# A change to a kernel

A Trainium2 kernel in Tile for eight cores. Each change is traced through the code before it is run; then its result is given, and at the end why.

## The inputs

From the reference program:

~~~python
kernel_name = 'mk_prb_d2_jaxref_r8_97765e'
~~~

The reference program's inputs, by name, type and shape, before any split over the cores:

~~~text
L0_attn_x: bfloat16 [4, 1024, 128]
L0_attn_wq: bfloat16 [128, 128]
L0_attn_aq: bfloat16 [16, 128]
L0_attn_bq: bfloat16 [128, 16]
L0_attn_wk: bfloat16 [128, 128]
L0_attn_ak: bfloat16 [16, 128]
L0_attn_bk: bfloat16 [128, 16]
L0_attn_wv: bfloat16 [128, 128]
L0_attn_av: bfloat16 [16, 128]
L0_attn_bv: bfloat16 [128, 16]
L0_attn_wo: bfloat16 [128, 128]
L0_attn_ao: bfloat16 [16, 128]
L0_attn_bo: bfloat16 [128, 16]
L0_ffn_Wr: bfloat16 [128, 8]
L0_ffn_W1: bfloat16 [8, 128, 512]
L0_ffn_W2: bfloat16 [8, 512, 128]
L0_ffn_W3: bfloat16 [8, 128, 512]
L1_attn_W: bfloat16 [768, 128]
L1_attn_b: bfloat16 [768]
L1_attn_Wd: bfloat16 [128, 256]
L1_ffn_gate_w: bfloat16 [128, 8]
L1_ffn_gate_b: bfloat16 [8]
L1_ffn_w1: bfloat16 [8, 128, 512]
L1_ffn_b1: bfloat16 [8, 512]
L1_ffn_w2: bfloat16 [8, 512, 128]
L1_ffn_b2: bfloat16 [8, 128]
~~~

## The kernel

This version passes the check below.

~~~python
import concourse.bass as bass
from concourse import mybir
from concourse.masks import make_identity
AF = mybir.ActivationFunctionType
ALU = mybir.AluOpType
BF = mybir.dt.bfloat16
F32 = mybir.dt.float32
U32 = mybir.dt.uint32
AX = mybir.AxisListType
ET = mybir.EngineType
GROUPS = [
    [(0, 0, 512)],
    [(1, 0, 448), (7, 448, 64)],
    [(2, 0, 384), (6, 384, 128)],
    [(3, 0, 320), (5, 320, 192)],
    [(4, 0, 256)],
]
def input_shard_spec():
    return {"L0_attn_x": (("core_a", "core_b"), None, None)}
def kernel(tc, ins, outs):
    nc = tc.nc
    V, S, G, T = nc.vector, nc.scalar, nc.gpsimd, nc.tensor
    with tc.sbuf_pool(name="cst", bufs=1) as cst, tc.sbuf_pool(name="wk", bufs=2) as wk:
        _body(tc, nc, V, S, G, T, cst, wk, ins, outs)
def _body(tc, nc, V, S, G, T, cst, wk, ins, outs):
    ins = {k: v[tuple(slice(None) for _ in v.shape)] for k, v in ins.items()}
    def sb(name, shape, dt=F32):
        return cst.tile(list(shape), dt, name=name)
    ld = nc.sync.dma_start
    x_all = sb("x_all", [128, 8, 128], BF)
    w4 = sb("w4", [128, 4, 128], BF)
    a4 = sb("a4", [16, 4, 128], BF)
    b4 = sb("b4", [128, 4, 16], BF)
    wr_b = sb("wr_b", [128, 2, 8], BF)
    W1 = sb("W1", [128, 8, 512], BF)
    W3 = sb("W3", [128, 8, 512], BF)
    W2 = sb("W2", [128, 8, 4, 128], BF)
    U1 = sb("U1", [128, 8, 512], BF)
    U2 = sb("U2", [128, 8, 4, 128], BF)
    x_src = ins["L0_attn_x"].rearrange("b (m h q c) d -> (b h) m q (c d)", h=2, q=16, c=4)
    for h in range(2):
        [nc.scalar, nc.sync][h].dma_start(out=x_all[:, 4 * h:4 * h + 4, :].rearrange("p c d -> p (c d)"), in_=x_src[h])
    def ld_w(i):
        n = "kqvo"[i]
        ld(out=w4[:, i, :], in_=ins["L0_attn_w" + n])
        ld(out=b4[:, i, :], in_=ins["L0_attn_b" + n])
        ld(out=a4[:, i, :], in_=ins["L0_attn_a" + n])
    def ld_w13(e, n):
        ld(out=W1[:, e:e + n], in_=ins["L0_ffn_W1"][e:e + n].rearrange("e d f -> d e f"))
        ld(out=W3[:, e:e + n], in_=ins["L0_ffn_W3"][e:e + n].rearrange("e d f -> d e f"))
    ld_w(0)
    ld_w(1)
    ld_w(2)
    ld(out=wr_b[:, 0, :], in_=ins["L0_ffn_Wr"])
    ld_w13(0, 2)
    ld_w(3)
    ld(out=W2[:, 0:4], in_=ins["L0_ffn_W2"][0:4].rearrange("e (p b) d -> p e b d", b=4))
    ld_w13(2, 2)
    ld(out=wr_b[:, 1, :], in_=ins["L1_ffn_gate_w"])
    wg = sb("wg", [128, 6, 128], BF)
    ld(out=wg[:], in_=ins["L1_attn_W"].rearrange("(k p) d -> p k d", p=128))
    wd = sb("wd", [128, 256], BF)
    ld(out=wd[:], in_=ins["L1_attn_Wd"])
    gb_b = sb("gb_b", [128, 8], BF)
    ld(out=gb_b[:], in_=ins["L1_ffn_gate_b"].unsqueeze(0).partition_broadcast(128).rearrange("p o e -> p (o e)"))
    b2_b = sb("b2_b", [16, 128], BF)
    for k in range(2):
        ld(out=b2_b[8 * k:8 * k + 8], in_=ins["L1_ffn_b2"])
    bg_b = sb("bg_b", [128, 6], BF)
    ld(out=bg_b[:], in_=ins["L1_attn_b"].rearrange("(k p) -> p k", p=128))
    b1_b = sb("b1_b", [128, 8, 4], BF)
    ld(out=b1_b[:], in_=ins["L1_ffn_b1"].rearrange("e (p b) -> p e b", b=4))
    ld_w13(4, 4)
    ld(out=W2[:, 4:8], in_=ins["L0_ffn_W2"][4:8].rearrange("e (p b) d -> p e b d", b=4))
    vaug = sb("vaug", [128, 8, 4, 4, 32], BF)
    id_f = sb("id_f", [128, 128])
    make_identity(nc, id_f[:])
    id_b = sb("id_b", [128, 128], BF)
    G.tensor_copy(id_b[:], id_f[:])
    msk2 = sb("msk2", [128, 2, 64], BF)
    G.memset(msk2[:], 1.0)
    G.affine_select(out=msk2[:], in_=msk2[:], pattern=[[64, 2], [1, 64]], compare_op=ALU.is_ge, fill=0.0, base=0, channel_multiplier=-1)
    iota8 = sb("iota8", [128, 8])
    G.iota(iota8[:], pattern=[[1, 8]], base=0, channel_multiplier=0, allow_small_or_imprecise_dtypes=True)
    ones_f = sb("ones_f", [128, 1])
    G.memset(ones_f[:], 1.0)
    perm = sb("perm", [128, 2, 128], BF)
    kmask = sb("kmask", [128, 4])
    msk = sb("msk", [128, 1, 64], BF)
    C = sb("C", [128, 2, 17])
    def ln_rs(mv, rs):
        V.tensor_scalar(out=rs, in0=mv, scalar1=1e-5, scalar2=None, op0=ALU.add)
        S.activation(rs, rs, AF.Ln)
        S.activation(rs, rs, AF.Exp, scale=-0.5)
    def ln_apply(eng, out, x, m, r):
        eng.tensor_scalar(out=out, in0=x, scalar1=m, scalar2=r, op0=ALU.subtract, op1=ALU.mult)
    def router(lg, x32, wr, name, bias=None, eps=False, use_tanh=False):
        l = sb(name + "l", [128, 4, 8])
        if bias is None:
            V.tensor_copy(l[:], lg[:])
        else:
            V.tensor_tensor(out=l[:], in0=lg[:], in1=bias.unsqueeze(1).broadcast_to([128, 4, 8]), op=ALU.add)
        mx = sb(name + "mx", [128, 4, 8])
        ix = sb(name + "ix", [128, 4, 8], U32)
        for c in range(4):
            V.max(out=mx[:, c, :], in_=l[:, c, :])
        ex = sb(name + "ex", [128, 4, 8])
        V.tensor_tensor(out=ex[:], in0=mx[:], in1=mx[:, :, 0:1].broadcast_to([128, 4, 8]), op=ALU.subtract)
        for c in range(4):
            V.max_index(out=ix[:, c, :], in_max=mx[:, c, :], in_values=l[:, c, :])
        ixf = sb(name + "ixf", [128, 4, 2])
        V.tensor_copy(ixf[:], ix[:, :, 0:2])
        cb = sb(name + "cb", [128, 4, 8])
        cb2 = sb(name + "cb2", [128, 4, 8])
        io = iota8[:].unsqueeze(1).broadcast_to([128, 4, 8])
        for k, t in ((0, cb), (1, cb2)):
            V.tensor_tensor(out=t[:], in0=io, in1=ixf[:, :, k:k + 1].broadcast_to([128, 4, 8]), op=ALU.is_equal)
        yield
        if use_tanh:
            S.activation(ex[:], ex[:], AF.Tanh, scale=0.5)
        else:
            S.activation(ex[:], ex[:], AF.Exp)
        yield
        if use_tanh:
            om = sb(name + "om", [128, 4, 8])
            V.tensor_scalar(out=om[:], in0=ex[:], scalar1=-1.0, scalar2=1.0, op0=ALU.mult, op1=ALU.add)
            V.reciprocal(om[:], om[:])
            V.scalar_tensor_tensor(out=ex[:], in0=ex[:], scalar=1.0, in1=om[:], op0=ALU.add, op1=ALU.mult)
        den = sb(name + "den", [128, 4, 1])
        V.tensor_tensor(out=den[:], in0=ex[:, :, 0:1], in1=ex[:, :, 1:2], op=ALU.add)
        if eps:
            sm = sb(name + "sm", [128, 4, 1])
            V.reduce_sum(out=sm[:], in_=ex[:], axis=AX.X)
            V.scalar_tensor_tensor(out=den[:], in0=sm[:], scalar=1e-9, in1=den[:], op0=ALU.mult, op1=ALU.add)
        V.reciprocal(den[:], den[:])
        w = sb(name + "w", [128, 4, 2])
        V.tensor_tensor(out=w[:], in0=ex[:, :, 0:2], in1=den[:].broadcast_to([128, 4, 2]), op=ALU.mult)
        for k, t in ((0, cb), (1, cb2)):
            V.tensor_tensor(out=t[:], in0=t[:], in1=w[:, :, k:k + 1].broadcast_to([128, 4, 8]), op=ALU.mult)
        V.tensor_tensor(out=cb[:], in0=cb[:], in1=cb2[:], op=ALU.add)
        yield cb
    cbd = nc.dram_tensor("cbd", [8, 512], F32)
    with tc.manual_schedule(engines={ET.Activation, ET.PE, ET.DVE, ET.Pool, ET.SP}):
        pid_v = V.partition_id()
        h_v = pid_v % 2
        h_t = T.partition_id() % 2
        V.reduce_sum(out=kmask[:], in_=id_f[:].rearrange("p (i j d) -> p j i d", j=4, d=8), axis=AX.XY)
        V.tensor_copy(msk[:], msk2[:, bass.ds(h_v, 1), :])
        for j in range(4):
            o = 16 * (j % 2) + 8
            G.memset(vaug[:, :, j, :, o:o + 8], 1.0)
            G.memset(vaug[:, :, j, :, 24 - o:40 - o], 0.0)
        G.memset(perm[:], 0.0)
        for k in range(2):
            G.tensor_copy(perm[:, k, :].rearrange("p (i jj r) -> p i jj r", jj=2, r=16)[:, :, :, 0:8], id_b[:].rearrange("p (i k jj d) -> p k i jj d", k=2, jj=2, d=8)[:, k])
        S.preload_act_table_set("natural_log_exp_and_others")
        with tc.psum_pool(name="ps", bufs=1) as ps:
            def bank(name, shape=(128, 512), dt=F32):
                return ps.tile(list(shape), dt, name=name, tag="hg", bufs=3)
            p4 = tc.psum_pool(name="p4", bufs=1)
            p4t = p4.__enter__()
            def bank2(name, shape=(128, 512), dt=F32):
                return p1t.tile(list(shape), dt, name=name, tag="y", bufs=4)
            def bankc(name, shape=(128, 512), dt=F32):
                return ps.tile(list(shape), dt, name=name, tag="cy")
            wmt = [bankc("wm")]
            def warm(n):
                for _ in range(n):
                    T.matmul(wmt[0][:, 0:128], lhsT=id_b[:], rhs=id_b[:], start=True, stop=True)
            bT = sb("bT", [16, 4, 128], BF)
            WT = sb("WT", [128, 4, 128], BF)
            fold_t = []
            def fold_a(lo, hi, ev):
                bt = bank("bt", (16, 4, 128), BF)
                fold_t.append(bt)
                for i in range(lo, hi):
                    T.transpose(bt[:, i, :], b4[:, i, :], id_b[:])
                ev(bT[:, lo:hi], bt[:, lo:hi])
            def fold_b(lo, hi, ev):
                wt = bank("wt", (128, 4, 128))
                for i in range(lo, hi):
                    T.matmul(wt[:, i, :], lhsT=w4[:, i, :], rhs=id_b[:], start=True, stop=False)
                    T.matmul(wt[:, i, :], lhsT=a4[:, i, :], rhs=bT[:, i, :], start=False, stop=True)
                ev(WT[:, lo:hi], wt[:, lo:hi])
            def s_16th(o, i):
                S.activation(o, i, AF.Copy, scale=1.0 / 16)
            def v_16th(o, i):
                V.tensor_scalar(out=o, in0=i, scalar1=1.0 / 16, scalar2=None, op0=ALU.mult)
            st = sb("st", [128, 8, 6])
            mva = sb("mva", [128, 8, 2])
            rsa = sb("rsa", [128, 8, 1])
            nmr = sb("nmr", [128, 8, 1])
            xna = sb("xna", [128, 8, 128], BF)
            xaT = sb("xaT", [128, 2, 512], BF)
            warm(16)
            fold_a(0, 2, lambda o, i: None)
            for h in range(2):
                lo, hi = 4 * h, 4 * h + 4
                for c in range(lo, hi):
                    V.bn_stats(out=st[:, c, :], in_=x_all[:, c, :])
                for c in range(lo, hi):
                    V.bn_aggr(out=mva[:, c, :], in_=st[:, c, :])
                ln_rs(mva[:, lo:hi, 1:2], rsa[:, lo:hi])
                if h == 0:
                    s_16th(bT[:, 0:2], fold_t[0][:, 0:2])
            V.scalar_tensor_tensor(out=nmr[:, 0:2], in0=mva[:, 0:2, 0:1], scalar=-1.0, in1=rsa[:, 0:2], op0=ALU.mult, op1=ALU.mult)
            for c in range(2):
                S.activation(xna[:, c, :], x_all[:, c, :], AF.Identity, bias=nmr[:, c, :], scale=rsa[:, c, :])
            warm(3)
            fold_b(0, 2, S.copy)
            warm(14)
            S.preload_act_table_set("exp_and_others")
            for c in range(2, 8):
                ln_apply(V, xna[:, c, :], x_all[:, c, :], mva[:, c, 0:1], rsa[:, c, :])
            for h in range(2):
                pta = bank("pta", (128, 4, 128), BF)
                for c in range(4):
                    T.transpose(pta[:, c, :], xna[:, 4 * h + c, :], id_b[:])
                V.tensor_copy(xaT[:, h, :].rearrange("d (p c) -> d c p", c=4), pta[:])
                warm(3)
            xo16 = sb("xo16", [128, 512], BF)
            KT = sb("KT", [128, 1024], BF)
            KTm = sb("KTm", [128, 4, 1024], BF)
            def kview(t, h):
                return t.rearrange("d (m h r) -> d m h r", h=2, r=64)[:, :, h, :]
            pks = []
            for h in range(2):
                pk = bank("pk")
                T.matmul(pk[:], lhsT=WT[:, 0, :], rhs=xaT[:, h, :], start=True, stop=True)
                pks.append(pk[:].rearrange("d (m r) -> d m r", r=64))
            pq = bank("pq")
            T.matmul(pq[:].unsqueeze(1), lhsT=WT[:, 1, :], rhs=xaT[:, bass.ds(h_t, 1), :], start=True, stop=True)
            QT = sb("QT", [128, 512], BF)
            V.tensor_scalar(out=kview(KTm[:, 0, :], 0), in0=pks[0], scalar1=kmask[:, 0:1], scalar2=None, op0=ALU.mult)
            S.activation(kview(KTm[:, 0, :], 1), pks[1], AF.Copy, scale=kmask[:, 0:1])
            V.tensor_copy(QT[:], pq[:])
            V.tensor_copy(kview(KT[:], 0), pks[0])
            V.tensor_copy(kview(KT[:], 1), pks[1])
            V.tensor_copy(xo16[:].unsqueeze(1), xaT[:, bass.ds(h_v, 1), :])
            xoc16 = sb("xoc16", [128, 4, 128], BF)
            xoc = xoc16[:].rearrange("d c p -> d (c p)")
            warm(6)
            steps = [(j, gi) for j in range(4) for gi in range(5)]
            NS = len(steps)
            sct, Pt, cur = {}, {}, {}
            def score(s):
                j, gi = steps[s]
                sc = p4t.tile([128, 4, 512], F32, name="scr", tag="sc")
                for kb, off, n in GROUPS[gi]:
                    for i in range(4):
                        T.matmul(sc[:, i, off:off + n], lhsT=KTm[32 * i:32 * i + 32, j, 128 * kb:128 * kb + 128], rhs=QT[32 * i:32 * i + 32, 512 - n:512], start=True, stop=True)
                sct[s] = sc
            def expo(s):
                j, gi = steps[s]
                P = Pt[(j, gi)] = wk.tile([128, 4, 512], BF, name="P", tag="P", bufs=6)
                wid = GROUPS[gi][-1][1] + GROUPS[gi][-1][2]
                S.activation(P[:, :, 0:wid], sct.pop(s)[:, :, 0:wid], AF.Exp, bias=-25.0, scale=1.0 / 8.0 ** 0.5)
                eng = V if s == NS - 1 else G
                for kb, off, n in GROUPS[gi]:
                    eng.tensor_tensor(out=P[:, :, off:off + 64], in0=P[:, :, off:off + 64], in1=msk[:].broadcast_to([128, 4, 64]), op=ALU.mult)
            cds = []
            def pv_group(q):
                j, gi = divmod(q, 5)
                P = Pt.pop((j, gi))
                first, last = gi == 0 and j != 1, gi == 4 and j != 0
                if first:
                    cur["ctx"] = bankc("ctx")
                ctx = cur["ctx"]
                for kb, off, n in GROUPS[gi]:
                    for i in range(4):
                        T.matmul(ctx[32 * i:32 * i + 32, 512 - n:512], lhsT=vaug[:, kb, j, i, :], rhs=P[:, i, off:off + n], start=first, stop=last, skip_group_check=True)
                if last and j < 3:
                    cd = sb("cd%d" % (j // 2), [128, 512])
                    V.tensor_copy(cd[:], ctx[:])
                    cds.append(cd)
                elif last:
                    V.tensor_tensor(out=cds[1][:], in0=cds[1][:], in1=ctx[:], op=ALU.add)
            hts, acs, xcs, cBs = {}, {}, {}, {}
            def xc_load(e):
                cBs[e] = wk.tile([128, 512], F32, name="cB", tag="cB", bufs=4)
                nc.sync.dma_start(out=cBs[e][:], in_=cbd[e:e + 1, :].partition_broadcast(128).rearrange("p o l -> p (o l)"))
            def xc(e):
                xcs[e] = sb("xc%d" % e, [128, 512], BF)
                G.tensor_tensor(out=xcs[e][:], in0=xo32[:].rearrange("d c p -> d (c p)"), in1=cBs.pop(e)[:], op=ALU.mult)
                if e + 4 < 8:
                    xc_load(e + 4)
            def ffn_ph(b):
                e, f = divmod(b, 4)
                ph = bank("ph")
                T.matmul(ph[:], lhsT=W1[:, e, f::4], rhs=xoc, start=True, stop=True)
                hts[b] = ph
            def ffn_t(b):
                t = wk.tile([128, 512], F32, name="t", tag="f32", bufs=3)
                S.activation(t[:], hts[b][:], AF.Tanh, scale=0.5)
                hts[b] = (t, hts[b])
            def ffn_u(b):
                t, ph = hts[b]
                u = wk.tile([128, 512], F32, name="u", tag="uu", bufs=8)
                V.scalar_tensor_tensor(out=u[:], in0=t[:], scalar=1.0, in1=ph[:], op0=ALU.add, op1=ALU.mult)
                hts[b] = u
            def ffn_pg(b):
                e, f = divmod(b, 4)
                pg = bank("pg")
                T.matmul(pg[:], lhsT=W3[:, e, f::4], rhs=xcs[e][:], start=True, stop=True)
                ac = wk.tile([128, 512], BF, name="ac", tag="ac", bufs=18)
                V.tensor_tensor(out=ac[:], in0=hts.pop(b)[:], in1=pg[:], op=ALU.mult)
                acs[b] = ac
            def ffn_y(b, y, first, last):
                e, f = divmod(b, 4)
                ac = acs.pop(b)
                for c in range(4):
                    T.matmul(y[:, c, :], lhsT=ac[:, 128 * c:128 * c + 128], rhs=W2[:, e, f, :], start=first and c == 0, stop=last and c == 3, skip_group_check=True)
            x_own = sb("x_own", [128, 4, 128], BF)
            mvo = sb("mvo", [128, 4, 1])
            rso = sb("rso", [128, 4, 1])
            xn = sb("xn", [128, 4, 128])
            xo32 = sb("xo32", [128, 4, 128])
            wr = sb("wr", [128, 2, 8])
            WgT = sb("WgT", [128, 6, 128], BF)
            WdT = sb("WdT", [128, 2, 128], BF)
            Wo = sb("Wo", [128, 2, 128], BF)
            y_sb = sb("y_sb", [128, 4, 128])
            cns, st8 = [], {}
            def own():
                V.tensor_copy(x_own[:], x_all[:, bass.ds(4 * h_v, 4), :])
                V.tensor_copy(mvo[:], mva[:, bass.ds(4 * h_v, 4), 0:1])
                V.tensor_copy(rso[:], rsa[:, bass.ds(4 * h_v, 4), :])
                for c in range(4):
                    ln_apply(V, xn[:, c, :], x_own[:, c, :], mvo[:, c, :], rso[:, c, :])
                V.tensor_copy(wr[:], wr_b[:])
                V.tensor_copy(xoc16[:], xo16[:].rearrange("d (p c) -> d c p", c=4))
            def own_T():
                pt = bank("pt", (128, 4, 128))
                for c in range(4):
                    T.transpose(pt[:, c, :], xn[:, c, :], id_f[:])
                V.tensor_copy(xo32[:], pt[:])
            def values(n):
                pv = bank("pv", (128, 4, 128))
                for k in range(4):
                    kb = 4 * n + k
                    for h in range(2):
                        T.matmul(pv[64 * h:64 * h + 64, k, :], lhsT=xaT[:, h, 64 * kb:64 * kb + 64], rhs=WT[:, 2, :], start=True, stop=True)
                pvr = pv[:].rearrange("p k (i j d) -> p k i j d", j=4, d=8)
                for j in range(4):
                    o = 16 * (j % 2)
                    V.tensor_copy(vaug[:, 4 * n:4 * n + 4, j, :, o:o + 8], pvr[:, :, :, j, :])
            def ktm(j):
                (V if j == 1 else G).tensor_scalar(out=KTm[:, j, :], in0=KT[:], scalar1=kmask[:, j:j + 1], scalar2=None, op0=ALU.mult)
            def logits0(lo, hi):
                if lo == 0:
                    st8["lg"] = bank("lgt", (128, 4, 8))
                for c in range(lo, hi):
                    T.matmul(st8["lg"][:, c, :], lhsT=xo32[:, c, :], rhs=wr[:, 0, :], start=True, stop=True)
                if hi == 4:
                    st8["r"] = router(st8["lg"], xo32, wr[:, 0, :], "r0")
                    next(st8["r"])
            def load_u():
                for e in range(0, 8, 4):
                    ld(out=U1[:, e:e + 4], in_=ins["L1_ffn_w1"][e:e + 4].rearrange("e d f -> d e f"))
                    ld(out=U2[:, e:e + 4], in_=ins["L1_ffn_w2"][e:e + 4].rearrange("e (p b) d -> p e b d", b=4))
            def router_act():
                next(st8["r"])
            def router_end():
                st8["cb"] = next(st8["r"])
            def combine_bcast():
                cbT_p = bank("cbT_p", (8, 4, 128))
                for c in range(4):
                    T.transpose(cbT_p[:, c, :], st8["cb"][:, c, :], id_f[:])
                cbT0 = sb("cbT0", [8, 4, 128])
                V.tensor_scalar(out=cbT0[:], in0=cbT_p[:], scalar1=0.5, scalar2=None, op0=ALU.mult)
                nc.sync.dma_start(out=cbd[:, :], in_=cbT0[:].rearrange("e c p -> e (c p)"))
                for e in range(4):
                    xc_load(e)
            def l1_wg():
                wgp = bank("wgp", (128, 6, 128), BF)
                for k in range(6):
                    T.transpose(wgp[:, k, :], wg[:, k, :], id_b[:])
                V.tensor_copy(WgT[:], wgp[:])
            def l1_wd():
                wdp = bank("wdp", (128, 2, 128), BF)
                for k in range(2):
                    T.transpose(wdp[:, k, :], wd[:, 128 * k:128 * k + 128], id_b[:])
                V.tensor_scalar(out=WdT[:], in0=wdp[:], scalar1=0.5, scalar2=None, op0=ALU.mult)
            def out_weights():
                wop = bank("wop", (128, 2, 128))
                for k in range(2):
                    T.matmul(wop[:, k, :], lhsT=perm[:, k, :], rhs=WT[:, 3, :], start=True, stop=True)
                V.tensor_copy(Wo[:], wop[:])
            def norm_a(k):
                dt_ = bank("dt_", (128, 4, 8))
                for c in range(4):
                    T.matmul(dt_[:, c, :], lhsT=cds[k][:, c::4], rhs=id_f[:, 8::16], start=True, stop=True)
                rd = wk.tile([128, 4, 8], F32, name="rd", tag="rd")
                V.reciprocal(rd[:], dt_[:])
                st8["rd%d" % k] = dt_
                rdx = wk.tile([128, 4, 8, 16], F32, name="rdx", tag="f32", bufs=3)
                G.tensor_copy(rdx[:], rd[:].unsqueeze(3).broadcast_to([128, 4, 8, 16]))
                st8["rdx%d" % k] = rdx
            good = sb("good", [128, 2, 32])
            gsum = sb("gsum", [128, 1])
            nok = sb("nok", [1, 1], mybir.dt.int32)
            def check_a(k):
                d = st8["rd%d" % k][:].rearrange("p c e -> p (c e)")
                V.tensor_scalar(out=good[:, k, :], in0=d, scalar1=1e30, scalar2=None, op0=ALU.is_le)
                V.scalar_tensor_tensor(out=good[:, k, :], in0=d, scalar=1e-25, in1=good[:, k, :], op0=ALU.is_ge, op1=ALU.mult)
            def check_b():
                V.reduce_sum(out=gsum[:], in_=good[:].rearrange("p k e -> p (k e)"), axis=AX.X)
                cnt = bankc("cnt", (1, 1))
                T.matmul(cnt[:], lhsT=gsum[:], rhs=ones_f[:], start=True, stop=True)
                V.tensor_copy(nok[:], cnt[:])
                st8["n_ok"] = nc.values_load(nok[:], min_val=0, max_val=8192)
            def norm_b(k):
                rb = bank("rb")
                for c in range(4):
                    T.matmul(rb[:, 128 * c:128 * c + 128], lhsT=st8["rdx%d" % k][:, c].rearrange("p a r -> p (a r)"), rhs=id_f[:], start=True, stop=True)
                cn = sb("cn%d" % len(cns), [128, 4, 128], BF)
                V.tensor_tensor(out=cn[:], in0=cds[k][:].rearrange("k (p c) -> k c p", c=4), in1=rb[:].rearrange("k (c p) -> k c p", c=4), op=ALU.mult)
                cns.append(cn)
            def out_proj(k, y, last):
                for c in range(4):
                    T.matmul(y[:, c, :], lhsT=cns[k][:, c, :], rhs=Wo[:, k, :], start=k == 0 and c == 0, stop=last and c == 3, skip_group_check=True)
            def l1_consts():
                G.tensor_scalar(out=bgh[:], in0=bg_b[:], scalar1=0.5, scalar2=None, op0=ALU.mult)
                G.tensor_scalar(out=bgp[:], in0=bg_b[:], scalar1=0.5, scalar2=None, op0=ALU.add)
                G.tensor_copy(gbf[:], gb_b[:])
                G.tensor_copy(b1f[:], b1_b[:])
                G.memset(C[:], 1.0)
            bgh = sb("bgh", [128, 6])
            bgp = sb("bgp", [128, 6])
            gbf = sb("gbf", [128, 8])
            b1f = sb("b1f", [128, 8, 4])
            early = {
                0: [lambda: values(0), own_T],
                1: [lambda: values(1), lambda: logits0(0, 4)],
                2: [router_end, lambda: ktm(1), combine_bcast],
            }
            fill = {
                5: [lambda: ktm(2)],
                4: [lambda: fold_a(3, 4, v_16th)],
                6: [lambda: fold_b(3, 4, V.tensor_copy)],
                9: [out_weights], 8: [load_u, lambda: ktm(3)],
                10: [l1_wg],
                11: [l1_wd],
                12: [l1_consts, lambda: norm_a(0), lambda: check_a(0)],
                13: [lambda: norm_b(0)],
            }
            def exact_attention():
                one = bass.ds
                def pt_(shape, name):
                    return wk.tile(list(shape), F32, name=name, tag="P", bufs=6)
                qt2 = sb("qt2", [128, 2, 4])
                G.iota(qt2[:], pattern=[[64, 2], [256, 4]], base=0, channel_multiplier=1, allow_small_or_imprecise_dtypes=True)
                G.tensor_scalar(out=qt2[64:128], in0=qt2[64:128], scalar1=64.0, scalar2=None, op0=ALU.add)
                qt = sb("qt", [128, 4])
                V.tensor_copy(qt[:].unsqueeze(1), qt2[:, one(h_v, 1), :])
                kt = pt_([128, 1024], "kt")
                G.iota(kt[:], pattern=[[1, 1024]], base=0, channel_multiplier=0, allow_small_or_imprecise_dtypes=True)
                qk2 = pt_([128, 2, 512], "qk2")
                G.iota(qk2[:], pattern=[[64, 2], [128, 8], [1, 64]], base=0, channel_multiplier=-1, allow_small_or_imprecise_dtypes=True)
                qk = wk.tile([128, 512], F32, name="qk", tag="cB", bufs=4)
                V.tensor_copy(qk[:].unsqueeze(1), qk2[:, one(h_v, 1), :])
                kb128 = sb("kb128", [128, 8])
                V.tensor_scalar(out=kb128[:], in0=iota8[:], scalar1=128.0, scalar2=None, op0=ALU.mult)
                mx = sb("mx", [128, 4, 4, 4])
                mxf = mx[:].rearrange("q c j i -> q (c j) i")
                ma = pt_([128, 1024], "ma")
                ss = pt_([128, 1024], "ss")
                Qc = wk.tile([128, 128], BF, name="Qc", tag="ac", bufs=18)
                Kc = wk.tile([128, 1024], BF, name="Kc", tag="uu", bufs=8)
                with tc.For_i(0, 16) as qj:
                    qc, j = qj // 4, qj % 4
                    V.tensor_copy(Qc[:], QT[:, one(qc * 128, 128)])
                    V.tensor_copy(Kc[:].unsqueeze(1), KTm[:, one(j, 1), :])
                    V.tensor_scalar(out=ma[:], in0=kt[:], scalar1=qt[:, one(qc, 1)], scalar2=-1e30, op0=ALU.is_gt, op1=ALU.mult)
                    for i in range(4):
                        for n in range(2):
                            sq = bank("sq")
                            T.matmul(sq[:], lhsT=Qc[32 * i:32 * i + 32, :], rhs=Kc[32 * i:32 * i + 32, 512 * n:512 * n + 512], start=True, stop=True)
                            V.tensor_tensor(out=ss[:, 512 * n:512 * n + 512], in0=sq[:], in1=ma[:, 512 * n:512 * n + 512], op=ALU.add)
                        V.reduce_max(out=mxf[:, one(qj, 1), i:i + 1], in_=ss[:].unsqueeze(1), axis=AX.X)
                pcs = sb("pcs", [128, 3, 4, 4, 4], BF)
                for t in range(3):
                    V.tensor_scalar(out=pcs[:, t], in0=mx[:], scalar1=-1.0, scalar2=None, op0=ALU.mult)
                    if t < 2:
                        V.tensor_tensor(out=mx[:], in0=mx[:], in1=pcs[:, t], op=ALU.add)
                zz = wk.tile([128, 128], BF, name="zz", tag="ac", bufs=18)
                V.memset(zz[:], 0.0)
                Z = wk.tile([128, 4, 128], BF, name="Z", tag="ac", bufs=18)
                q2 = wk.tile([128, 512], BF, name="q2", tag="ac", bufs=18)
                k2 = wk.tile([128, 1024], BF, name="k2", tag="uu", bufs=8)
                ecd = pt_([128, 2, 512], "ecd")
                V.memset(ecd[:], 0.0)
                kk = wk.tile([128, 128], BF, name="kk", tag="ac", bufs=18)
                vv = wk.tile([128, 4, 32], BF, name="vv", tag="ac", bufs=18)
                keep = sb("keep", [128, 4])
                V.tensor_scalar(out=keep[:], in0=kmask[:], scalar1=-1.0, scalar2=1.0, op0=ALU.mult, op1=ALU.add)
                P = wk.tile([128, 4, 512], BF, name="P", tag="P", bufs=6)
                se = wk.tile([128, 512], F32, name="se", tag="f32", bufs=3)
                mk = wk.tile([128, 1, 512], BF, name="mk", tag="ac", bufs=18)
                with tc.For_i(0, 4) as j:
                    jn = (j + 1) % 4
                    V.memset(Z[:], 0.0)
                    for t in range(3):
                        V.tensor_copy(Z[:].rearrange("q c (i g d) -> q c g i d", g=4, d=8)[:, :, one(jn, 1), :, t], pcs[:, t, :, one(j, 1), :])
                    pz_ = bank("pz_")
                    for c in range(4):
                        T.matmul(pz_[:, 128 * c:128 * c + 128], lhsT=Z[:, c, :], rhs=id_b[:], start=True, stop=True)
                    V.scalar_tensor_tensor(out=q2[:], in0=QT[:], scalar=keep[:, one(jn, 1)], in1=pz_[:], op0=ALU.mult, op1=ALU.add)
                    V.tensor_scalar(out=k2[:].unsqueeze(1), in0=KTm[:, one(j, 1), :], scalar1=kmask[:, one(jn, 1)], scalar2=None, op0=ALU.add)
                    ctx = bankc("ectx")
                    T.matmul(ctx[:], lhsT=zz[:], rhs=QT[:], start=True, stop=False, skip_group_check=True)
                    with tc.For_i(0, 8) as kb:
                        V.tensor_scalar(out=mk[:, 0, :], in0=qk[:], scalar1=kb128[:, one(kb, 1)], scalar2=None, op0=ALU.is_ge)
                        V.tensor_copy(kk[:], k2[:, one(kb * 128, 128)])
                        V.tensor_copy(vv[:].unsqueeze(1).unsqueeze(1), vaug[:, one(kb, 1), one(j, 1), :, :])
                        for i in range(4):
                            sc = bank("esc")
                            T.matmul(sc[:], lhsT=kk[32 * i:32 * i + 32, :], rhs=q2[32 * i:32 * i + 32, :], start=True, stop=True)
                            V.tensor_scalar(out=se[:], in0=sc[:], scalar1=0.0, scalar2=None, op0=ALU.min)
                            S.activation(P[:, i, :], se[:], AF.Exp, scale=1.0 / 8.0 ** 0.5)
                        V.tensor_tensor(out=P[:], in0=P[:], in1=mk[:].broadcast_to([128, 4, 512]), op=ALU.mult)
                        for i in range(4):
                            T.matmul(ctx[32 * i:32 * i + 32, :], lhsT=vv[:, i, :], rhs=P[:, i, :], start=False, stop=False, skip_group_check=True)
                    V.tensor_tensor(out=ecd[:, one(j // 2, 1), :], in0=ecd[:, one(j // 2, 1), :], in1=ctx[:].unsqueeze(1), op=ALU.add)
                for k in range(2):
                    V.tensor_copy(cds[k][:], ecd[:, k, :])
                    norm_a(k)
                    norm_b(k)
                for k in range(2):
                    for c in range(4):
                        T.matmul(yo[:, c, :], lhsT=cns[2 + k][:, c, :], rhs=Wo[:, k, :], start=k == 0 and c == 0, stop=k == 1 and c == 3, skip_group_check=True)
            TN = {s: 2 for s in range(3, 19)}
            PG = {s: 2 for s in range(5, 20)}
            PV = {2: [0, 1], 13: [10, 11], 14: [12, 13], 15: [14], 18: [15, 16, 17], 19: [18]}
            PV.update({q + 1: [q] for q in range(2, 10)})
            WIN = ((11, 12, 6), (16, 17, 6))
            XC = {s: s - 4 for s in range(4, 12)}
            nb, ng, ny, win = 0, 0, 0, None
            def pg(n):
                nonlocal ng
                for _ in range(n):
                    if ng < nu:
                        ffn_pg(ng)
                        ng += 1
            fold_a(2, 3, v_16th)
            score(0)
            fold_b(2, 3, V.tensor_copy)
            own()
            nu = 0
            for s in range(NS):
                if s == 2:
                    router_act()
                expo(s)
                tn, gn = TN.get(s, 0), PG.get(s, 0)
                pg(1 if gn else 0)
                if tn:
                    ffn_ph(nb)
                for q in PV.get(s, []):
                    pv_group(q)
                if tn > 1:
                    ffn_ph(nb + 1)
                if s in XC:
                    xc(XC[s])
                for f in early.get(s, []):
                    f()
                if s < 2:
                    warm(8)
                for i in range(tn):
                    ffn_t(nb + i)
                if s + 1 < NS:
                    score(s + 1)
                for i in range(tn):
                    ffn_u(nb + i)
                for f in fill.get(s, []):
                    f()
                for n, (lo, hi, k) in enumerate(WIN):
                    if s == lo:
                        win = bankc("yw", (128, 4, 128))
                        first_y = ny
                    if lo <= s <= hi:
                        for i in range(k):
                            if ny < ng:
                                ffn_y(ny, win, ny == first_y, False)
                                ny += 1
                    if s == hi:
                        V.tensor_tensor(out=y_sb[:], in0=y_sb[:] if n else x_own[:], in1=win[:], op=ALU.add)
                pg(gn - 1)
                nb += tn
                nu = nb
            p4.__exit__(None, None, None)
            p1 = tc.psum_pool(name="p1", bufs=1)
            p1t = p1.__enter__()
            yl = bank2("yl", (128, 4, 128))
            yo = bank2("yo", (128, 4, 128))
            first_y = ny
            def ys_(k):
                nonlocal ny
                for _ in range(k):
                    if ny < ng:
                        ffn_y(ny, yl, ny == first_y, False)
                        ny += 1
            pv_group(19)
            ys_(4)
            norm_a(1)
            check_a(1)
            pg(4)
            ys_(4)
            norm_b(1)
            pg(4)
            out_proj(0, yo, False)
            out_proj(1, yo, True)
            check_b()
            S.preload_act_table_set("natural_log_exp_and_others")
            pg(32)
            ys_(32)
            ysv = sb("ysv", [128, 4, 128])
            V.tensor_tensor(out=ysv[:], in0=yl[:], in1=y_sb[:], op=ALU.add)
            with tc.If(st8["n_ok"] < 8192):
                exact_attention()
            x1 = sb("x1", [128, 4, 128])
            V.tensor_tensor(out=x1[:], in0=yo[:], in1=ysv[:], op=ALU.add)
            st1 = sb("st1", [128, 4, 6])
            mv1 = sb("mv1", [128, 4, 2])
            rs1 = sb("rs1", [128, 4, 1])
            xn1 = sb("xn1", [128, 4, 128])
            for c in range(4):
                V.bn_stats(out=st1[:, c, :], in_=x1[:, c, :])
            for c in range(4):
                V.bn_aggr(out=mv1[:, c, :], in_=st1[:, c, :])
            ln_rs(mv1[:, :, 1:2], rs1[:])
            nm1 = sb("nm1", [128, 4, 1])
            V.scalar_tensor_tensor(out=nm1[:, 2:4], in0=mv1[:, 2:4, 0:1], scalar=-1.0, in1=rs1[:, 2:4], op0=ALU.mult, op1=ALU.mult)
            pt1 = bank("pt1", (128, 4, 128))
            for c in (0, 2, 1, 3):
                if c < 2:
                    ln_apply(V, xn1[:, c, :], x1[:, c, :], mv1[:, c, 0:1], rs1[:, c, :])
                else:
                    S.activation(xn1[:, c, :], x1[:, c, :], AF.Identity, bias=nm1[:, c, :], scale=rs1[:, c, :])
            S.preload_act_table_set("gelu_and_others")
            wmt[0] = bankc("wm1")
            warm(24)
            for c in (0, 2, 1, 3):
                T.transpose(pt1[:, c, :], xn1[:, c, :], id_f[:])
                warm(2)
            xp16 = sb("xp16", [128, 4, 128], BF)
            xp32 = sb("xp32", [128, 4, 128])
            V.tensor_copy(xp16[:], pt1[:])
            V.tensor_copy(xp32[:], pt1[:])
            warm(6)
            xpl = xp16[:].rearrange("d c p -> d p c")
            xpc = xp16[:].rearrange("d c p -> d (c p)")
            phs, accs, ys = {}, {}, {}
            def l1_ph(b):
                e, f = divmod(b, 4)
                ph = bank("ph")
                T.matmul(ph[:], lhsT=U1[:, e, f::4], rhs=xpc, start=True, stop=True)
                phs[b] = ph
            def l1_act(b):
                e, f = divmod(b, 4)
                ac = wk.tile([128, 512], BF, name="ac", tag="ac", bufs=18)
                S.activation(ac[:], phs.pop(b)[:], AF.Gelu, bias=b1f[:, e, f:f + 1])
                accs[b] = ac
            def l1_y(b):
                e, f = divmod(b, 4)
                if f == 0:
                    ys[e] = bank2("y", (128, 4, 128))
                y = ys[e]
                ac = accs.pop(b)
                for c in range(4):
                    T.matmul(y[:, c, :], lhsT=ac[:, 128 * c:128 * c + 128], rhs=U2[:, e, f, :], start=f == 0 and c == 0, stop=f == 3 and c == 3, skip_group_check=True)
                if f == 3 and e > 0:
                    l1_comb(e)
            def l1_comb(e):
                y = ys[e]
                for c in range(4):
                    V.scalar_tensor_tensor(out=(ob if e == 7 else x1)[:, c, :], in0=y[:, c, :], scalar=l1["cb"][:, c, e:e + 1], in1=x1[:, c, :], op0=ALU.mult, op1=ALU.add)
            Ft = sb("Ft", [128, 2, 512])
            Ut = sb("Ut", [128, 2, 512])
            gts = [(g, k) for k in (2, 0, 1) for g in range(2)]
            zt, sgs = {}, {}
            def gate_mm(n):
                g, k = gts[n]
                z = bank("z")
                T.matmul(z[:], lhsT=WgT[:, 2 * k + g, :], rhs=xpl, start=True, stop=True)
                zt[n] = z
            def gate_act(n):
                g, k = gts[n]
                t = wk.tile([128, 512], F32, name="t", tag="uu" if k == 1 else "f32", bufs=8 if k == 1 else 3)
                S.activation(t[:], zt[n][:], AF.Tanh, bias=bgh[:, 2 * k + g:2 * k + g + 1], scale=0.5)
                zt[n] = (zt[n], t)
                if k == 0:
                    G.tensor_scalar(out=Ft[:, g, :], in0=t[:], scalar1=0.5, scalar2=0.5, op0=ALU.mult, op1=ALU.add)
                if k == 2:
                    sg = wk.tile([128, 512], F32, name="sg", tag="uu", bufs=8)
                    G.tensor_scalar(out=sg[:], in0=t[:], scalar1=0.5, scalar2=0.5, op0=ALU.mult, op1=ALU.add)
                    V.scalar_tensor_tensor(out=sg[:], in0=zt[n][0][:], scalar=bgp[:, 4 + g:5 + g], in1=sg[:], op0=ALU.add, op1=ALU.max)
                    sgs[g] = sg
                if k == 1:
                    V.scalar_tensor_tensor(out=Ut[:, g, :], in0=t[:], scalar=1.0, in1=sgs[g][:], op0=ALU.add, op1=ALU.mult)
            Fs = sb("Fs", [128, 2, 8])
            ex = sb("ex", [128, 2, 2, 8])
            Fr = Ft[:].rearrange("p g (m r) -> p g m r", r=64)
            hl = sb("hl", [128, 2, 512])
            exg = sb("exg", [128, 8, 32])
            seq = sb("seq", [128, 2, 2, 8, 2])
            car = sb("car", [128, 2, 8])
            hb = KT[:].rearrange("p (g t) -> p g t", g=2)
            cbT = sb("cbT", [16, 4, 128], BF)
            ob = sb("ob", [128, 4, 128], BF)
            l1 = {}
            def logits1(lo, hi):
                if lo == 0:
                    l1["lg"] = bank2("lg1", (128, 4, 8))
                for c in range(lo, hi):
                    T.matmul(l1["lg"][:, c, :], lhsT=xp32[:, c, :], rhs=wr[:, 1, :], start=True, stop=True)
            def route_a():
                l1["r"] = router(l1["lg"], xp32, wr[:, 1, :], "r1", bias=gbf[:], eps=True, use_tanh=True)
                next(l1["r"])
            def route_b():
                next(l1["r"])
                l1["cb"] = next(l1["r"])
            def prods():
                G.tensor_copy(Fs[:], Ft[:, :, 0::64])
                pt_ = wk.tile([128, 2, 8, 32], F32, name="prd", tag="uu", bufs=8)
                G.tensor_tensor(out=pt_[:], in0=Fr[:, :, :, 0:32], in1=Fr[:, :, :, 32:64], op=ALU.mult)
                G.memset(Ft[:, :, 0::64], 0.0)
                w = 16
                while w:
                    o = pt_[:, :, :, 0:w] if w > 1 else ex[:, 1].unsqueeze(3)
                    G.tensor_tensor(out=o, in0=pt_[:, :, :, 0:w], in1=pt_[:, :, :, w:2 * w], op=ALU.mult)
                    w //= 2
            def scan(out, g):
                V.tensor_tensor_scan(out=out[:, g, :], data0=Ft[:, g, :], data1=Ut[:, g, :], initial=0.0, op0=ALU.mult, op1=ALU.add)
            def local(g):
                scan(hl, g)
                if g == 1:
                    V.tensor_copy(ex[:, 0], hl[:, :, 63::64])
            def carries():
                pr = exg[:].rearrange("p (b h) f -> p b h f", h=2)[:, bass.ds(pid_v // 2, 1)]
                V.tensor_copy(seq[:].rearrange("p a g m h -> p h (a g m)"), pr.rearrange("p b h f -> p (b h) f"))
                for g in range(2):
                    V.tensor_tensor_scan(out=C[:, g, 1:17], data0=seq[:, 1, g].rearrange("p m h -> p (m h)"), data1=seq[:, 0, g].rearrange("p m h -> p (m h)"), initial=1.0, op0=ALU.mult, op1=ALU.add)
                V.tensor_tensor(out=car[:].unsqueeze(3), in0=C[:, :, 0:16].rearrange("p g (m h) -> p g m h", h=2)[:, :, :, bass.ds(h_v, 1)], in1=Fs[:].unsqueeze(3), op=ALU.mult)
                V.tensor_tensor(out=Ut[:, :, 0::64], in0=Ut[:, :, 0::64], in1=car[:], op=ALU.add)
            def comb_T():
                cp = sb("cp", [128, 4, 16], BF)
                V.tensor_copy(cp[:, :, 0:8], l1["cb"][:])
                V.tensor_tensor(out=cp[:, :, 8:16], in0=l1["cb"][:], in1=cp[:, :, 0:8], op=ALU.subtract)
                l1["cp"] = cp
            def comb_T2():
                cp = l1["cp"]
                cbp = bankc("cbp", (16, 4, 128), BF)
                for c in range(4):
                    T.transpose(cbp[:, c, :], cp[:, c, :], id_b[:])
                V.tensor_copy(cbT[:], cbp[:])
            def gru_out(n):
                if n == 0:
                    l1["pz"] = bankc("pz", (128, 4, 128))
                    for c in range(4):
                        T.matmul(l1["pz"][:, c, :], lhsT=cbT[:, c, :], rhs=b2_b[:], start=c == 0, stop=False, skip_group_check=True)
                    return
                for c in (2 * n - 2, 2 * n - 1):
                    for g in range(2):
                        T.matmul(l1["pz"][:, c, :], lhsT=hb[:, g, c::4], rhs=WdT[:, g, :], start=False, stop=c == 3 and g == 1, skip_group_check=True)
                if n == 2:
                    V.tensor_tensor(out=x1[:], in0=x1[:], in1=l1["pz"][:], op=ALU.add)
            for n in range(3):
                gate_mm(n)
            logits1(0, 4)
            for n in range(6):
                gate_act(n)
                if n == 1:
                    route_a()
                if n == 3:
                    prods()
                if n + 3 < 6:
                    gate_mm(n + 3)
                else:
                    l1_ph(n - 3)
                warm(4)
            route_b()
            local(0)
            comb_T()
            local(1)
            fill1 = {
                7: [comb_T2, lambda: l1_comb(0)],
                15: [carries],
                16: [lambda: scan(hb, 0)],
                18: [lambda: scan(hb, 1)],
            }
            for b in range(32):
                l1_act(b)
                for f in fill1.get(b, []):
                    f()
                if b == 1:
                    with tc.collective(replica_groups=[list(range(8))], shared_outs=[exg[:]], sems=1) as cc:
                        (recv,) = cc.sems
                        cc.remote_dma_broadcast_einops(exg[:], ex[:].rearrange("p a g m -> p (a g m)"), remote_sem=recv, repeat="R p f -> S p R f")
                        cc.wait_inc(recv, 16, acquire=[exg[:]])
                if b + 3 < 32:
                    l1_ph(b + 3)
                if b >= 1:
                    l1_y(b - 1)
                if b >= 27 and b < 30:
                    gru_out(b - 27)
            l1_y(31)
            og = W1
            with tc.collective(replica_groups=[list(range(8))], shared_outs=[og[:]], sems=1) as cc:
                (recv,) = cc.sems
                cc.remote_dma_broadcast_einops(og[:], ob[:].rearrange("p c d -> p (c d)"), remote_sem=recv, repeat="R p f -> S p R f")
                cc.wait_inc(recv, 16, acquire=[og[:]])
            ov = outs[0].rearrange("b (m h q c) d -> b h m q (c d)", h=2, q=16, c=4)
            for r in range(8):
                [nc.sync, nc.scalar, nc.gpsimd][(0, 2, 1, 0, 1, 2, 0, 1)[r]].dma_start(out=ov[r // 2, r % 2], in_=og[:, r, :])
            p1.__exit__(None, None, None)
~~~

## The check

Each version is built for the chip and then run in the instruction-level simulator with its race detector on. The run must end, and the outputs must be finite and agree with the reference within bounds. A version can fail by a data race, a semaphore race, a deadlock, NaN or inf, wrong values, a read of memory that it has not written, or a refusal by the build. The simulator fills memory that was never written with NaN and refuses most reads of bytes that still belong to an earlier tile. Tile gives a tile its slot at its first write; tiles of one tag take their slots in the order in which the code first writes them, while other ready work may be reordered; a deadlock over slots is found when the kernel is built.

## Change 1, to the kernel above

~~~diff
--- before.py
+++ after.py
@@ -430,11 +430,14 @@
             gbf = sb("gbf", [128, 8])
             b1f = sb("b1f", [128, 8, 4])
             early = {
-                0: [lambda: values(0), own_T],
-                1: [lambda: values(1), lambda: logits0(0, 4)],
-                2: [router_end, lambda: ktm(1), combine_bcast],
+                0: [lambda: values(0)],
+                1: [lambda: values(1)],
+                2: [lambda: logits0(0, 4)],
             }
             fill = {
+                0: [own_T],
+                2: [lambda: ktm(1)],
+                3: [router_end, combine_bcast],
                 5: [lambda: ktm(2)],
                 4: [lambda: fold_a(3, 4, v_16th)],
                 6: [lambda: fold_b(3, 4, V.tensor_copy)],
@@ -529,12 +532,12 @@
                 for k in range(2):
                     for c in range(4):
                         T.matmul(yo[:, c, :], lhsT=cns[2 + k][:, c, :], rhs=Wo[:, k, :], start=k == 0 and c == 0, stop=k == 1 and c == 3, skip_group_check=True)
-            TN = {s: 2 for s in range(3, 19)}
-            PG = {s: 2 for s in range(5, 20)}
+            TN = {s: 2 for s in range(2, 18)}
+            PG = {s: 2 for s in range(6, 19)}
             PV = {2: [0, 1], 13: [10, 11], 14: [12, 13], 15: [14], 18: [15, 16, 17], 19: [18]}
             PV.update({q + 1: [q] for q in range(2, 10)})
-            WIN = ((11, 12, 6), (16, 17, 6))
-            XC = {s: s - 4 for s in range(4, 12)}
+            WIN = ((11, 12, 3), (16, 17, 3))
+            XC = {s: s - 5 for s in range(5, 13)}
             nb, ng, ny, win = 0, 0, 0, None
             def pg(n):
                 nonlocal ng
@@ -542,13 +545,27 @@
                     if ng < nu:
                         ffn_pg(ng)
                         ng += 1
+            def window(s, half):
+                nonlocal win, first_y, ny
+                for n, (lo, hi, k) in enumerate(WIN):
+                    if s == lo and half == 0:
+                        win = bankc("yw", (128, 4, 128))
+                        first_y = ny
+                    if lo <= s <= hi:
+                        for _ in range(k):
+                            if ny < ng:
+                                ffn_y(ny, win, ny == first_y, False)
+                                ny += 1
+                    if s == hi and half == 1:
+                        V.tensor_tensor(out=y_sb[:], in0=y_sb[:] if n else x_own[:], in1=win[:], op=ALU.add)
+            first_y = 0
             fold_a(2, 3, v_16th)
             score(0)
             fold_b(2, 3, V.tensor_copy)
             own()
             nu = 0
             for s in range(NS):
-                if s == 2:
+                if s == 3:
                     router_act()
                 expo(s)
                 tn, gn = TN.get(s, 0), PG.get(s, 0)
@@ -561,6 +578,7 @@
                     ffn_ph(nb + 1)
                 if s in XC:
                     xc(XC[s])
+                window(s, 0)
                 for f in early.get(s, []):
                     f()
                 if s < 2:
@@ -573,17 +591,7 @@
                     ffn_u(nb + i)
                 for f in fill.get(s, []):
                     f()
-                for n, (lo, hi, k) in enumerate(WIN):
-                    if s == lo:
-                        win = bankc("yw", (128, 4, 128))
-                        first_y = ny
-                    if lo <= s <= hi:
-                        for i in range(k):
-                            if ny < ng:
-                                ffn_y(ny, win, ny == first_y, False)
-                                ny += 1
-                    if s == hi:
-                        V.tensor_tensor(out=y_sb[:], in0=y_sb[:] if n else x_own[:], in1=win[:], op=ALU.add)
+                window(s, 1)
                 pg(gn - 1)
                 nb += tn
                 nu = nb
@@ -600,16 +608,17 @@
                         ffn_y(ny, yl, ny == first_y, False)
                         ny += 1
             pv_group(19)
-            ys_(4)
+            out_proj(0, yo, False)
+            ys_(2)
             norm_a(1)
             check_a(1)
-            pg(4)
+            check_b()
+            pg(2)
             ys_(4)
             norm_b(1)
-            pg(4)
-            out_proj(0, yo, False)
+            pg(2)
+            ys_(2)
             out_proj(1, yo, True)
-            check_b()
             S.preload_act_table_set("natural_log_exp_and_others")
             pg(32)
             ys_(32)
@@ -641,7 +650,6 @@
             warm(24)
             for c in (0, 2, 1, 3):
                 T.transpose(pt1[:, c, :], xn1[:, c, :], id_f[:])
-                warm(2)
             xp16 = sb("xp16", [128, 4, 128], BF)
             xp32 = sb("xp32", [128, 4, 128])
             V.tensor_copy(xp16[:], pt1[:])
~~~

### Trace

1. The hunks in order.
 - `early`/`fill`: `own_T`, `logits0`, `router_end`, `combine_bcast` and `ktm(1)` move later. This touches tag `hg` (3 banks), `xo32`, `cbd`, `cB` and `KTm[:, 1]`.
 - `TN` runs over s = 2..17 instead of 3..18, and `PG` over 6..18 instead of 5..19. This touches tags `hg`, `f32` (3), `uu` (8) and `ac` (18). `WIN` counts halve, and `XC` covers s = 5..12.
 - The window code becomes `window(s, half)`, called twice per step. It touches `cy` (one bank) and `y_sb`.
 - `router_act` moves from s = 2 to s = 3.
 - Tail: `out_proj(0, ...)` and `check_b` move up, and the `pg`/`ys_` counts change. This touches `yo`, `cnt` and `nok`.
 - `warm(2)` leaves the transpose loop of `pt1`.

2. Router order. Does every value exist before its reader? `own_T` writes `xo32` at s = 0 and `logits0(0, 4)` reads it at s = 2; `wr` is written in `own()` before the loop. The first `next` sits in `logits0` (s = 2), the second in `router_act` (top of s = 3), and the third in `router_end` (fill of s = 3), which receives `cb`. `combine_bcast` follows in the same list, so `cB` tiles 0..3 are requested at s = 3. `xc(0)` at s = 5 pops the first, and `xc_load(4)` takes a slot after that read is written. Each later `xc` does the same. The four `cB` slots suffice.

3. `ktm(1)` at the end of s = 2: its first reader is `score(5)` (j = 1), issued at s = 4. `values(0)` and `values(1)` stay at s = 0 and 1, before `pv_group(0)` at s = 2, which reads key block 0, and `pv_group(1)`, which reads 1 and 7. These orders hold.

4. Tag `hg` on the early steps. At s = 2 the new tiles are ph0, ph1 and `lgt`: three tiles for three banks. `lgt` is read by the copy at the head of `router`; ph0 and ph1 by `ffn_t` and `ffn_u`. At s = 3, ph2 and ph3 reuse banks whose readers were all written in s = 2, and `cbT_p` comes after `ffn_u(3)`. No bank is held by a reader that comes later in the code.

5. Tag `uu`: how many `u` tiles are alive? `ffn_u(b)` makes one with `tag="uu", bufs=8`. Its only reader is in `ffn_pg(b)`: `V.tensor_tensor(out=ac[:], in0=hts.pop(b)[:], in1=pg[:], op=ALU.mult)`. Running the loop with the new tables:
 - s = 2: `tn` = 2, `PG.get(2, 0)` = 0. Writes u0, u1. `pg(gn - 1)` is `pg(-1)`, an empty range. Then nb = nu = 2.
 - s = 3: u2, u3; nu = 4.
 - s = 4: u4, u5; nu = 6.
 - s = 5: `PG` starts at 6, so gn is still 0. u6, u7; nu = 8.
 At the end of s = 5, eight tiles are alive, ng = 0, and all eight slots are taken.

6. s = 6, the first step with gn = 2. `pg(1 if gn else 0)` issues `ffn_pg(0)`, since ng = 0 < nu = 8. It reads u0, so slot 0 becomes free. Then `ffn_ph(8)`, `pv_group(5)`, `ffn_ph(9)`, `xc(1)`, the two `ffn_t` and `score(7)` are issued. Next comes `for i in range(tn): ffn_u(nb + i)` with nb = 8. `ffn_u(8)` takes the slot of u0. `ffn_u(9)` needs a second free slot.

7. Who frees that slot? The next release is u1's, made by the reader in `ffn_pg(1)`. At s = 6 that call is `pg(gn - 1)`, which stands after the `ffn_u` loop, after `fill[6]` and after `window(s, 1)`. Both `ffn_u(9)` and the multiply of `ffn_pg(1)` are Vector instructions. The Vector queue is strict FIFO in the Trainium skill's page on PSUM. `ffn_u(9)` waits for a release that an instruction behind it on the same queue must make.

8. Might scheduling put `ffn_pg(1)` in front? The whole loop stands in `with tc.manual_schedule(engines={ET.Activation, ET.PE, ET.DVE, ET.Pool, ET.SP})`, which names the Vector engine, so its instructions are taken in the written order. How the builder treats that mode internally is not printed; its name and the engine set point to fixed order, and the code's hand-placed interleaving relies on it.

9. Cross-check against the passing tables: u0..u3 at s = 3 and 4, then at s = 5 `ffn_pg(0)` before u4 and u5 leaves a peak of 5 tiles, and each later step frees two for two written. The new peak is 8 − 1 + 2 = 9 against 8 slots. Starting `TN` one step earlier and `PG` one step later adds four tiles, one more than fits.

10. Tag `cy`: the first context runs over q = 0..9 and is copied out at s = 10; `yw` covers s = 11 and 12; the next context s = 13..15; `yw` s = 16 and 17; the last context starts at s = 18. `window(s, 1)` at s = 12 and 17 reads `win` before the next tile. One bank is enough.

11. Tag `ac`: had the loop gone on, one `ffn_pg` at the start of s = 6 and two per step after that would give 11 results before the first `ffn_y` at s = 11, within 18. Windows consume 3 + 3 per step, 24 in all.

12. Tail: `cns[0]` is written at s = 13, ahead of `out_proj(0, yo, False)`; `yo` and `yl` are separate tiles. `check_b` follows `check_a(1)`, so both halves of `good` are written, and `cnt` takes the `cy` bank after the add of the last context. `norm_b(1)` still precedes `out_proj(1, yo, True)`. Dropping `warm(2)` removes only writes to `wm1`, which nothing reads.

13. Weighing: the one fault found is the ninth live `uu` tile at s = 6, where `ffn_u(9)` waits for `ffn_pg(1)` behind it on the Vector queue. It does not depend on timing, and it is met when slots are assigned, before any value can be compared. The forecast is a deadlock over slots, reported by the build; the remaining doubt is whether the builder could move `ffn_pg(1)` forward.

Verdict before the run: it deadlocks (chance of passing: 4 in 100).

### Result

The version deadlocked.

~~~text
concourse.bass_interp.DeadlockException: Deadlock detected!
Tile u_645 (needed by I-646, InstTensorScalarPtr from kernel.py::299) is waiting for a slot of tag 'uu' of pool 'wk' (bufs=8); all of that tag's slots are held by u_489, u_518, u_520, u_570, u_572, u_605, u_607, u_643.
Tile pg_659 (needed by I-660, InstMatmult from kernel.py::304) is waiting for a slot of tag 'hg' of pool 'ps' (bufs=3); all of that tag's slots are held by pg_651, ph_624, wt_647.
Tile cB_722 (needed by I-723, InstDMACopy from kernel.py::281) is waiting for a slot of tag 'cB' (without tag= or offset=, a tile's tag is its name) of pool 'wk' (bufs=4); all of that tag's slots are held by cB_544, cB_590, cB_628, cB_677.
If the tiles on a line above must be live at the same time, raise bufs= for their tag or give some of them another tag.
Core 0, ins I-650, InstTensorCopy from kernel.py::184 deadlocked waiting for instruction I-646, InstTensorScalarPtr from kernel.py::299 to start in instruction I-650
Core 0, ins I-654, InstTensorTensor from kernel.py::306 deadlocked waiting for instruction I-650, InstTensorCopy from kernel.py::184 to start in instruction I-654
Core 0, ins I-662, InstTensorTensor from kernel.py::306 deadlocked waiting for instruction I-660, InstMatmult from kernel.py::304 to complete in instruction I-662
Core 0, ins I-662, InstTensorTensor from kernel.py::306 deadlocked waiting for instruction I-654, InstTensorTensor from kernel.py::306 to start in instruction I-662
Core 0, ins I-664, InstMatmult from kernel.py::290 deadlocked waiting for instruction I-660, InstMatmult from kernel.py::304 to start in instruction I-664
Core 0, ins I-665, InstMatmult from kernel.py::271 deadlocked waiting for instruction I-664, InstMatmult from kernel.py::290 to start in instruction I-665
Core 0, ins I-666, InstMatmult from kernel.py::271 deadlocked waiting for instruction I-665, InstMatmult from kernel.py::271 to start in instruction I-666
[cut]
~~~

## Trying a fix

Steps 5 to 7 found this fault: `u_645`, needed by I-646, is the tile of `ffn_u(9)`, and the eight listed holders are u1 to u8. I-654 is the multiply of `ffn_pg(1)`, blocked behind I-646. The `hg` and `cB` lines are likely consequences; the message is cut.

~~~diff
--- before.py
+++ after.py
@@ -534,5 +534,5 @@
                         T.matmul(yo[:, c, :], lhsT=cns[2 + k][:, c, :], rhs=Wo[:, k, :], start=k == 0 and c == 0, stop=k == 1 and c == 3, skip_group_check=True)
             TN = {s: 2 for s in range(2, 18)}
-            PG = {s: 2 for s in range(6, 19)}
+            PG = {s: 2 for s in range(5, 19)}
             PV = {2: [0, 1], 13: [10, 11], 14: [12, 13], 15: [14], 18: [15, 16, 17], 19: [18]}
             PV.update({q + 1: [q] for q in range(2, 10)})
@@ -570,5 +570,5 @@
                 expo(s)
                 tn, gn = TN.get(s, 0), PG.get(s, 0)
-                pg(1 if gn else 0)
+                pg(1 if gn and s > 5 else 0)
                 if tn:
                     ffn_ph(nb)
~~~

`ffn_pg(0)` now closes s = 5, after `xc(0)`; the guard keeps it from running before `xcs[0]` exists. Seven `uu` tiles enter s = 6, one is freed, two are written: peak 8 of 8, likewise through s = 17. Tag `ac` peaks at 12 of 18, and `hg` stays within three. Windows consume 24 blocks, the tail 8. The main risk is a hidden fault in the moved tail or router. Chance of passing: 86 in 100.

The patched version passed the check.

The run confirms that the patched order builds and passes the check; the patched version was not run on a chip. The patch cures the fault: `ffn_pg(0)` frees a slot at the end of s = 5, and no step then needs a ninth. It gives up part of the change, the start of `PG` at s = 6, by one block at the end of a step. Raising `bufs=` of `uu` was another place, its room untested.

## Why change 1 failed

The rule that decides the case comes from the code and the message: a tile waits at its first write for a slot, and the written Vector order cannot pass that write to reach the release. In the passing kernel `PG` began at 5 and `TN` at 3, so releases began before slots ran short: the peak was five live tiles in eight slots.

On a chip. The build stops while the instructions are being ordered, so no program exists and nothing reaches a chip.

The trace in hindsight. Steps 5 to 7 decided it. Step 2 is false in "Each later `xc` does the same": `if e + 4 < 8` lets only `xc(0)` to `xc(3)` load. Step 11 is false in "24 in all" for the failing tables: at `window(17, 1)` ng is 23, so `if ny < ng` stops at 23. In the patched version one more block is ready, and the windows do take 24. Neither slip touches the cause. Step 8 rested on the name of `manual_schedule`, whose inner working is not printed; the waits in the message settle that Vector kept the written order. The recount of step 9, 5 plus 4 giving 9 against 8, holds; only its "each later step frees two for two written" overreaches, since at s = 19 the passing tables free two and write none.

To carry over. When a change starts a producer earlier or its consumer later in a hand-ordered loop, count the live tiles of each tag at every first write. A release by the engine that makes the write counts only if it is written ahead of the write; a release by another engine counts if that engine can reach it without waiting for the write.
